# A change to a kernel

A Trainium2 kernel in Tile for eight cores. Each change is traced through the code before it is run; then its result is given, and at the end why.

## The inputs

From the reference program:

~~~python
kernel_name = 'mk_adj_ffn_d1_adj_r2_495cfe'
_drawn_inputs = setup_float32
def setup_float32(seed: int=0):
    np.random.seed(seed)
    _w = jnp.asarray
    def _rec_inputs():
        import jax
        import jax.numpy as jnp
        _gk = jax.random.key(0)
        x = 4.136e-05 + 0.9999 * jax.random.normal(jax.random.fold_in(_gk, 1), (2048, 256), jnp.float32)
        _a = jax.random.bernoulli(jax.random.fold_in(_gk, 2), 0.00195312, (2048, 2048))
        _a = jnp.logical_or(_a, jnp.swapaxes(_a, -1, -2))
        _af = _a.astype(jnp.float32)
        adj = _af
        return (x, adj)
    x, adj = _rec_inputs()
    def _L0_gnn_setup():
        import jax, jax.numpy as jnp
        import numpy as np
        N = 8192
        D_IN = 256
        D_OUT = 256
        AVG_DEG = 32.0
        key = jax.random.key(0)
        k1, k2, k3, k4 = jax.random.split(key, 4)
        p = AVG_DEG / N
        adjacency = (jax.random.uniform(k1, (N, N)) < p).astype(jnp.float32)
        adjacency = jnp.maximum(adjacency, adjacency.T)
        node_degree = jnp.sum(adjacency, axis=1, keepdims=True) + 1.0
        x = jax.random.normal(k2, (N, D_IN), dtype=jnp.float32)
        W = jax.random.normal(k3, (D_IN, D_OUT), dtype=jnp.float32) * (1.0 / np.sqrt(D_IN))
        b = jax.random.normal(k4, (D_OUT,), dtype=jnp.float32) * 0.01
        return {'x': x, 'adjacency': adjacency, 'node_degree': node_degree, 'W': W, 'b': b}
    _L0_gnn_all = _L0_gnn_setup()
    _L0_gnn_in = {k: v for k, v in _L0_gnn_all.items() if k in ('W', 'b')}
    del _L0_gnn_all
    def _L0_ffn_setup():
        import jax, jax.numpy as jnp
        import numpy as np
        E = 8
        K = 1
        D = 256
        I = 1024
        B, T = (2, 1024)
        key = jax.random.key(0)
        ks = jax.random.split(key, 7)
        s = 0.02
        x = jax.random.normal(ks[0], (B, T, D), jnp.float32)
        gate_w = jax.random.normal(ks[1], (E, D), jnp.float32) * s
        w1 = jax.random.normal(ks[2], (E, I, D), jnp.float32) * s
        w2 = jax.random.normal(ks[3], (E, D, I), jnp.float32) * s
        w3 = jax.random.normal(ks[4], (E, I, D), jnp.float32) * s
        sw1 = jax.random.normal(ks[5], (I, D), jnp.float32) * s
        sw2 = jax.random.normal(ks[6], (D, I), jnp.float32) * s
        return {'x': x, 'gate_w': gate_w, 'w1': w1, 'w2': w2, 'w3': w3, 'sw1': sw1, 'sw2': sw2}
    _L0_ffn_all = _L0_ffn_setup()
    _L0_ffn_in = {k: v for k, v in _L0_ffn_all.items() if k in ('gate_w', 'w1', 'w2', 'w3', 'sw1', 'sw2')}
    del _L0_ffn_all
    return {'x': x, 'adj': adj, 'L0_gnn_W': _L0_gnn_in['W'], 'L0_gnn_b': _L0_gnn_in['b'], 'L0_ffn_gate_w': _L0_ffn_in['gate_w'], 'L0_ffn_w1': _L0_ffn_in['w1'], 'L0_ffn_w2': _L0_ffn_in['w2'], 'L0_ffn_w3': _L0_ffn_in['w3'], 'L0_ffn_sw1': _L0_ffn_in['sw1'], 'L0_ffn_sw2': _L0_ffn_in['sw2']}
def setup_float32(seed=0):
    import zlib
    import numpy as np
    out = dict(_drawn_inputs(seed))
    spreads = {}
    factors = {'L0_gnn_b': 8.0}
    for name, (base, spread) in spreads.items():
        noise = np.random.default_rng([zlib.crc32(name.encode()), seed]).standard_normal(out[name].shape)
        drawn = base * np.exp(spread * noise) if base else spread * noise
        out[name] = jnp.asarray(drawn.astype(out[name].dtype))
    for name, factor in factors.items():
        out[name] = (out[name] * factor).astype(out[name].dtype)
    return out
def setup_inputs():
    return {k: jnp.asarray(v).astype(jnp.bfloat16) for k, v in setup_float32(0).items()}
~~~

## The kernel

This version passes the check below.

~~~python
import concourse.bass as bass
import concourse.tile as tile
from concourse import mybir
from concourse.replica_groups import get_cc_xor_peer_info
BF = mybir.dt.bfloat16
F16 = mybir.dt.float16
F32 = mybir.dt.float32
U32 = mybir.dt.uint32
I32 = mybir.dt.int32
ALU = mybir.AluOpType
ACT = mybir.ActivationFunctionType
ENG = mybir.EngineType
AX = mybir.AxisListType
GROUPS = [list(range(8))]
CORES = ("core_a", "core_b", "hbm")
E, D, I, CAP = 8, 256, 1024, 64
NS = E * CAP
EPS = 1e-5
GATHER = (0, 1, 2, 13)
LIM = (32, 64)
def input_shard_spec():
    return {
        "x": (CORES, None),
        "adj": (CORES, None),
        "L0_ffn_sw1": (CORES, None),
        "L0_ffn_sw2": (None, CORES),
    }
def kernel(tc, ins, outs):
    with (
        tc.sbuf_pool(name="cst", bufs=1) as cst,
        tc.sbuf_pool(name="wk", bufs=1) as wk,
        tc.sbuf_pool(name="rot", bufs=3) as rot,
        tc.tile_pool(name="dram", bufs=1, space=bass.MemoryType.DRAM) as dram,
        tc.psum_pool(name="ptr", bufs=3) as ptr,
        tc.psum_pool(name="pmm", bufs=5) as pmm,
        tc.manual_schedule(engines={ENG.PE, ENG.Activation, ENG.DVE, ENG.Pool, ENG.SP}),
    ):
        body(tc, ins, outs[0], cst, wk, rot, ptr, pmm, dram)
def body(tc, ins, out, cst, wk, rot, ptr, pmm, dram):
    nc = tc.nc
    V, A, P, G = nc.vector, nc.scalar, nc.tensor, nc.gpsimd
    def after(inst, other, why):
        tc.add_manual_dep(inst.ins, other.ins.name,
                          mybir.DependencyInfo(mybir.DependencyClass.Sync, mybir.DependencyReason.DATA), reason=why)
    yg = [wk.tile([128, 8, 128], BF, name=f"yg{r}{k}") for r in range(2) for k in range(2)]
    swg = [wk.tile([128, 8, 256], BF, name=f"swg{k}") for k in range(2)]
    recv = wk.tile([128, E, 2 * CAP], BF, name="recv")
    yr = [wk.tile([128, 1 + (c == 0), D], BF, name=f"yr{c}") for c in range(3)]
    ev = [wk.tile([128, 7, D], BF, name=f"ev{r}") for r in range(2)]
    shared = [t[:] for t in (*yg, *swg, recv, *yr, *ev)]
    with tc.collective(replica_groups=GROUPS, shared_outs=shared, sems=14) as cc:
        steps(tc, nc, ins, out, cst, wk, rot, ptr, pmm, dram, cc, yg, swg, recv, yr, ev, V, A, P, G, after)
def steps(tc, nc, ins, out, cst, wk, rot, ptr, pmm, dram, cc, yg, swg, recv, yr, ev, V, A, P, G, after):
    A.preload_act_table(ACT.Sqrt)
    xo = wk.tile([128, 2, D], BF, name="xo")
    nc.sync.dma_start(out=xo[:], in_=ins["x"].rearrange("(r p) d -> p r d", p=128))
    Wsb = cst.tile([128, 2, D], BF, name="Wsb")
    nc.sync.dma_start(out=Wsb[:], in_=ins["L0_gnn_W"].rearrange("(k p) n -> p k n", p=128))
    adjn = wk.tile([128, 2, 2048], BF, name="adjn")
    av = ins["adj"].rearrange("(r p) j -> p r j", p=128)
    gw = cst.tile([8, D], BF, name="gw")
    bB = cst.tile([128, D], BF, name="bB")
    gc = cst.tile([128, D], BF, name="gc")
    G.memset(gc[:], 0.0)
    for q in range(4):
        nc.sync.dma_start(out=adjn[:, :, 512 * q:512 * q + 512], in_=av[:, :, 512 * q:512 * q + 512])
    nc.sync.dma_start(out=bB[:], in_=ins["L0_gnn_b"][:].unsqueeze(0).to_broadcast([128, D]))
    nc.sync.dma_start(out=gw[:], in_=ins["L0_ffn_gate_w"][:, :])
    me = nc.sync.partition_id()
    ident = cst.tile([128, 128], BF, name="ident")
    ones = cst.tile([128, 128], BF, name="ones")
    tri = cst.tile([128, 128], BF, name="tri")
    neg = cst.tile([128, 128], BF, name="neg")
    epst = cst.tile([128, 1], F32, name="epst")
    V.memset(ones[:], 1.0)
    V.memset(neg[:], -1.0)
    V.memset(epst[:], EPS)
    G.affine_select(out=ident[:], in_=ones[:], compare_op=ALU.is_equal, fill=0.0, base=0,
                    pattern=[[-1, 128]], channel_multiplier=1)
    G.affine_select(out=tri[:], in_=ones[:], compare_op=ALU.is_gt, fill=0.0, base=0,
                    pattern=[[1, 128]], channel_multiplier=-1)
    key = cst.tile([128, 4, E, 16], F16, name="key")
    G.iota(key[:], pattern=[[16, 4], [256, E], [1, 16]], base=0, channel_multiplier=0,
           allow_small_or_imprecise_dtypes=True)
    io8 = cst.tile([128, 2, E], U32, name="io8")
    G.iota(io8[:], pattern=[[0, 2], [1, E]], base=0, channel_multiplier=0)
    key8 = cst.tile([128, E], BF, name="key8")
    G.iota(key8[:], pattern=[[2, E]], base=0, channel_multiplier=0, allow_small_or_imprecise_dtypes=True)
    kp = cst.tile([128, 4], F32, name="kp")
    G.iota(kp[:], pattern=[[16, 4]], base=0, channel_multiplier=1, allow_small_or_imprecise_dtypes=True)
    p16 = cst.tile([128, 4], I32, name="p16")
    G.iota(p16[:], pattern=[[0, 4]], base=0, channel_multiplier=1)
    mhalf = cst.tile([128, 2], F32, name="mhalf")
    G.memset(mhalf[:], -0.5)
    def stats(src, name):
        st = rot.tile([128, 2, 6], F32, name=name + "_st")
        mv = rot.tile([128, 2, 2], F32, name=name + "_mv")
        for k in range(2):
            V.bn_stats(out=st[:, k, :], in_=src[:, k, :])
        for k in range(2):
            V.bn_aggr(out=mv[:, k, :], in_=st[:, k, :])
        return mv
    adjT = wk.tile([128, 16, 256], BF, name="adjT")
    def adj_chunk(q):
        pt = ptr.tile([128, 4, 256], BF, name="pt")
        for k in range(4):
            j = 4 * q + k
            for r in range(2):
                P.transpose(pt[:, k, 128 * r:128 * r + 128], adjn[:, r, 128 * j:128 * j + 128], ident[:])
        (A.copy if q % 2 else V.tensor_copy)(out=adjT[:, 4 * q:4 * q + 4, :], in_=pt[:])
    def keep_warm(n):
        w = ptr.tile([128, 4, 128], F32, name="pt")
        P.matmul(w[:, 0:n], lhsT=ones[:], rhs=ones[:].unsqueeze(1).to_broadcast([128, n, 128]), start=True, stop=True)
    for _ in range(4):
        keep_warm(4)
    xT = wk.tile([128, 2, 2, 128], BF, name="xT")
    pt = ptr.tile([128, 2, 2, 128], BF, name="pt")
    for r in range(2):
        for m in range(2):
            P.transpose(pt[:, r, m, :], xo[:, r, 128 * m:128 * m + 128], ident[:])
    ncs = pmm.tile([128, D], F32, name="mm")
    for k in range(2):
        P.matmul(ncs[:], lhsT=neg[:], rhs=Wsb[:, k, :], start=k == 0, stop=k == 1)
    for r in range(2):
        A.copy(out=xT[:, r], in_=pt[:, r])
    mvx = stats(xo, "lno")
    ncb = wk.tile([128, D], F32, name="ncb")
    V.tensor_copy(out=ncb[:], in_=ncs[:])
    rsx = wk.tile([128, 2], F32, name="rsx")
    A.activation(rsx[:], mvx[:, :, 1], ACT.Sqrt, bias=epst[:])
    yo = [wk.tile([128, D], BF, name=f"yo{r}") for r in range(2)]
    yc = wk.tile([128, 2, D], F32, name="yc")
    yps = [pmm.tile([128, D], F32, name="mm") for r in range(2)]
    V.reciprocal(out=rsx[:], in_=rsx[:])
    held = []
    for r in range(2):
        for m in range(2):
            P.matmul(yps[r][:], lhsT=xT[:, r, m, :], rhs=Wsb[:, m, :], start=m == 0, stop=m == 1)
        for c in (slice(0, 128), slice(128, 256)) if r == 0 else (slice(0, 256),):
            V.scalar_tensor_tensor(out=yc[:, r, c], in0=ncb[:, c], scalar=mvx[:, r, 0:1], in1=yps[r][:, c],
                                   op0=ALU.mult, op1=ALU.add)
            held.append(A.mul(out=yo[r][:, c], in_=yc[:, r, c], mul=rsx[:, r:r + 1]))
    for k in range(4):
        inc = cc.remote_dma_broadcast_einops(yg[k][:], yo[k // 2][:, 128 * (k % 2):128 * (k % 2) + 128],
                                             remote_sem=cc.sems[GATHER[k]], repeat="R p f -> S p R f")
        cc.wait_inc(cc.sems[GATHER[k]], inc, acquire=[yg[k][:]])
    swo = [wk.tile([128, 256], BF, name=f"swo{k}") for k in range(2)]
    after(nc.sync.dma_start(out=swo[0][:], in_=ins["L0_ffn_sw1"][:, :]), held[1], "behind the gather")
    after(nc.sync.dma_start(out=swo[1][:].rearrange("p (k i) -> p k i", k=2),
                            in_=ins["L0_ffn_sw2"].rearrange("(k p) i -> p k i", p=128)), held[2], "behind the gather")
    w1n = wk.tile([128, 8, D], BF, name="w1n")
    w3n = wk.tile([128, 8, D], BF, name="w3n")
    w2n = wk.tile([128, 2, I], BF, name="w2n")
    mine = bass.ds(me, 1)
    for t, src in ((w1n, ins["L0_ffn_w1"][mine, :, :].rearrange("e (t p) d -> p (e t) d", p=128)),
                   (w3n, ins["L0_ffn_w3"][mine, :, :].rearrange("e (t p) d -> p (e t) d", p=128)),
                   (w2n, ins["L0_ffn_w2"][mine, :, :].rearrange("e (t p) i -> p (e t) i", p=128))):
        after(nc.sync.dma_start(out=t[:], in_=src), held[2], "weights behind the gather")
    gm = cst.tile([8, 1], F32, name="gm")
    gj = cst.tile([8, D], F32, name="gj")
    gT = cst.tile([128, 2, 8], BF, name="gT")
    gps = [pmm.tile([128, D], F32, name="mm") for r in range(2)]
    adj_chunk(0)
    adj_chunk(1)
    adj_chunk(2)
    for r in range(2):
        P.matmul(gps[r][:], lhsT=ident[:], rhs=yo[r][:], start=True, stop=False)
    adj_chunk(3)
    swT = wk.tile([128, 2, 256], BF, name="swT")
    def sw_turn():
        pt = ptr.tile([128, 2, 256], BF, name="pt")
        for k in range(2):
            for m in range(2):
                P.transpose(pt[:, k, 128 * m:128 * m + 128], swo[k][:, 128 * m:128 * m + 128], ident[:])
        A.copy(out=swT[:], in_=pt[:])
    def sw_gather(k):
        inc = cc.remote_dma_broadcast_einops(swg[k][:], swT[:, k, :], remote_sem=cc.sems[3 + 9 * k],
                                             repeat="R p f -> S p R f")
        cc.wait_inc(cc.sems[3 + 9 * k], inc, acquire=[swg[k][:]])
    deg = wk.tile([128, 2], F32, name="deg")
    rdeg = wk.tile([128, 2], F32, name="rdeg")
    junk = wk.tile([128, 2048], BF, name="junk")
    dg1 = wk.tile([128, 128], BF, name="dg1")
    yb = [wk.tile([128, D], BF, name=f"yb{r}") for r in range(2)]
    for r in range(2):
        G.tensor_tensor(out=yb[r][:], in0=yo[r][:], in1=bB[:], op=ALU.add)
    for r in range(2):
        V.tensor_scalar(out=junk[:], in0=adjn[:, r, :], scalar1=0.0, scalar2=0.0, op0=ALU.not_equal,
                        op1=ALU.add, accum_out=deg[:, r:r + 1])
        V.tensor_scalar(out=deg[:, r:r + 1], in0=deg[:, r:r + 1], scalar1=1.0, scalar2=None, op0=ALU.max)
        if r == 0:
            V.reciprocal(out=rdeg[:, r:r + 1], in_=deg[:, r:r + 1])
    V.tensor_scalar(out=dg1[:], in0=ident[:], scalar1=deg[:, 1:2], scalar2=None, op0=ALU.mult)
    V.reciprocal(out=rdeg[:, 1:2], in_=deg[:, 1:2])
    w1T = wk.tile([128, 2, I], BF, name="w1T")
    w3T = wk.tile([128, 2, I], BF, name="w3T")
    w2T = wk.tile([128, 8, D], BF, name="w2T")
    def w_turn(pt, w, k, half):
        for t in range(4):
            P.transpose(pt[:, 128 * t:128 * t + 128], (w1n, w3n)[w][:, 4 * half + t, 128 * k:128 * k + 128], ident[:])
    def w_up(w, k, half):
        pt = ptr.tile([128, 512], BF, name="pt")
        w_turn(pt, w, k, half)
        A.copy(out=(w1T, w3T)[w][:, k, 512 * half:512 * half + 512], in_=pt[:])
    def w_up_both(w, half):
        pt = pmm.tile([128, 2, 512], BF, name="mm")
        for k in range(2):
            w_turn(pt[:, k], w, k, half)
        return dict(out=(w1T, w3T)[w][:, :, 512 * half:512 * half + 512], in_=pt[:])
    def w_down(q, eng=A.copy):
        pt = ptr.tile([128, 2, D], BF, name="pt")
        for t in range(2):
            for k in range(2):
                i = 2 * q + t
                P.transpose(pt[:, t, 128 * k:128 * k + 128], w2n[:, k, 128 * i:128 * i + 128], ident[:])
        eng(out=w2T[:, 2 * q:2 * q + 2, :], in_=pt[:])
    ru = wk.tile([128, 2, D], BF, name="ru")
    x1 = wk.tile([128, 2, D], BF, name="x1")
    st = wk.tile([128, 2, 6], F32, name="lnh_st")
    mvh = wk.tile([128, 2, 2], F32, name="lnh_mv")
    x1T = wk.tile([128, 2, 2, 128], BF, name="x1T")
    rsh = wk.tile([128, 2], F32, name="rsh")
    vh = wk.tile([128, 2], F32, name="vh")
    nmr = wk.tile([128, 1], F32, name="nmr")
    lgs = wk.tile([128, 2, 8], F32, name="lgs")
    mx = wk.tile([128, 2, 8], F32, name="mx")
    ix = wk.tile([128, 2, 8], U32, name="ix")
    oh = wk.tile([128, 2, 8], BF, name="oh")
    slot = wk.tile([128, 2], F32, name="slot")
    ck = wk.tile([128, 2, 8], F32, name="ck")
    h = wk.tile([128, 2, D], BF, name="h")
    hT = wk.tile([128, 2, 256], BF, name="hT")
    S = [wk.tile([128, LIM[r] // 16, E, 16], BF, name=f"S{r}") for r in range(2)]
    def neighbours(r, k):
        for s in range(8):
            P.matmul(gps[r][:, 128 * k:128 * k + 128], lhsT=adjT[:, 2 * s + 1, 128 * r:128 * r + 128],
                     rhs=yg[2 + k][:, s, :], start=False, stop=s == 7 and k == 1 and r == 0)
    def first_half():
        for k, half in ((0, range(6)), (1, range(6)), (0, (6, 7)), (1, (6, 7))):
            for s in half:
                for r in range(2):
                    P.matmul(gps[r][:, 128 * k:128 * k + 128], lhsT=adjT[:, 2 * s, 128 * r:128 * r + 128],
                             rhs=yg[k][:, s, :], start=False, stop=False)
    def x1_turn(r):
        pt = ptr.tile([128, 2, 128], BF, name="pt")
        for m in range(2):
            P.transpose(pt[:, m, :], x1[:, r, 128 * m:128 * m + 128], ident[:])
        A.copy(out=x1T[:, r], in_=pt[:])
    gate = pmm.tile([128, 4, 8], F32, name="mm")
    lg, cn = gate[:, 0:2], gate[:, 2:4]
    def logits(r):
        for m in range(2):
            P.matmul(lg[:, r, :], lhsT=x1T[:, r, m, :], rhs=gT[:, m, :], start=m == 0, stop=m == 1)
    def counts(r):
        P.matmul(cn[:, r, :], lhsT=ones[:], rhs=key8[:], start=True, stop=False)
        if r:
            P.matmul(cn[:, r, :], lhsT=ones[:], rhs=oh[:, 0, :], start=False, stop=False)
        P.matmul(cn[:, r, :], lhsT=tri[:], rhs=oh[:, r, :], start=False, stop=True)
    def pick(r):
        V.scalar_tensor_tensor(out=ck[:, r, :], in0=cn[:, r, :], scalar=1.0, in1=oh[:, r, :], op0=ALU.mult,
                               op1=ALU.mult, accum_out=slot[:, r:r + 1])
    def spread(r):
        V.tensor_scalar(out=S[r][:], in0=key[:, :LIM[r] // 16], scalar1=slot[:, r:r + 1], scalar2=None,
                        op0=ALU.is_equal)
    def variance(r):
        V.tensor_scalar(out=vh[:, r:r + 1], in0=mvh[:, r, 1:2], scalar1=EPS, scalar2=None, op0=ALU.add)
        G.tensor_tensor(out=rsh[:, r:r + 1], in0=vh[:, r:r + 1], in1=mhalf[:, 0:1], op=ALU.pow)
    def onehot(r):
        V.tensor_tensor(out=oh[:, r, :], in0=io8[:, r, :], in1=ix[:, r, 0:1].to_broadcast([128, 8]), op=ALU.is_equal)
    first_half()
    A.preload_act_table(ACT.Gelu)
    A.activation(gj[:], gw[:], ACT.Identity, scale=-1.0 / D, accum_out=gm[:])
    A.activation(gc[0:8, :], gw[:], ACT.Identity, bias=gm[:])
    for r in range(2):
        for k in range(2):
            neighbours(r, k)
    P.matmul(gps[1][:], lhsT=dg1[:], rhs=yb[1][:], start=False, stop=True)
    V.scalar_tensor_tensor(out=ru[:, 0, :], in0=gps[0][:], scalar=rdeg[:, 0:1], in1=yb[0][:], op0=ALU.mult, op1=ALU.add)
    V.scalar_tensor_tensor(out=x1[:, 0, :], in0=ru[:, 0, :], scalar=0.0, in1=xo[:, 0, :], op0=ALU.max, op1=ALU.add)
    A.activation(ru[:, 1, :], gps[1][:], ACT.Relu, scale=rdeg[:, 1:2])
    V.bn_stats(out=st[:, 0, :], in_=x1[:, 0, :])
    V.bn_aggr(out=mvh[:, 0, :], in_=st[:, 0, :])
    variance(0)
    V.tensor_add(out=x1[:, 1, :], in0=ru[:, 1, :], in1=xo[:, 1, :])
    V.bn_stats(out=st[:, 1, :], in_=x1[:, 1, :])
    x1_turn(0)
    pt = ptr.tile([128, 2, 128], BF, name="pt")
    for m in range(2):
        P.transpose(pt[:, m, :], gc[:, 128 * m:128 * m + 128], ident[:])
    A.copy(out=gT[:], in_=pt[:, :, 0:8])
    sw_turn()
    sw_gather(0)
    later_a = w_up_both(0, 1)
    logits(0)
    x1_turn(1)
    w_up(0, 0, 0)
    w_up(0, 1, 0)
    V.tensor_copy(out=lgs[:, 0, :], in_=lg[:, 0, :])
    V.bn_aggr(out=mvh[:, 1, :], in_=st[:, 1, :])
    V.max(out=mx[:, 0, :], in_=lgs[:, 0, :])
    variance(1)
    G.tensor_scalar(out=h[:, 1, 0:128], in0=x1[:, 1, 0:128], scalar1=mvh[:, 1, 0:1], scalar2=rsh[:, 1:2],
                    op0=ALU.subtract, op1=ALU.mult)
    V.max_index(out=ix[:, 0, :], in_max=mx[:, 0, :], in_values=lgs[:, 0, :])
    logits(1)
    V.tensor_copy(out=lgs[:, 1, :], in_=lg[:, 1, :])
    onehot(0)
    V.max(out=mx[:, 1, :], in_=lgs[:, 1, :])
    later_b = w_up_both(1, 1)
    counts(0)
    V.tensor_scalar(out=h[:, 0, :], in0=x1[:, 0, :], scalar1=mvh[:, 0, 0:1], scalar2=rsh[:, 0:1],
                    op0=ALU.subtract, op1=ALU.mult)
    V.max_index(out=ix[:, 1, :], in_max=mx[:, 1, :], in_values=lgs[:, 1, :])
    V.scalar_tensor_tensor(out=nmr[:], in0=mvh[:, 1, 0:1], scalar=-1.0, in1=rsh[:, 1:2], op0=ALU.mult, op1=ALU.mult)
    A.activation(h[:, 1, 128:256], x1[:, 1, 128:256], ACT.Identity, bias=nmr[:], scale=rsh[:, 1:2])
    pick(0)
    onehot(1)
    later_c = w_up_both(1, 0)
    counts(1)
    spread(0)
    pick(1)
    spread(1)
    slotk = wk.tile([128, 2], F16, name="slotk")
    V.tensor_copy(out=slotk[:], in_=slot[:])
    slots = dram.tile([2, 128], F16, name="slots")
    slotB = wk.tile([128, 2, 128], F16, name="slotB")
    nc.sync.dma_start(out=slots[:].rearrange("r p -> p r"), in_=slotk[:])
    nc.sync.dma_start(out=slotB[:], in_=slots[:].unsqueeze(0).to_broadcast([128, 2, 128]))
    send = wk.tile([128, E, 2, CAP], BF, name="send")
    def dispatch(m, r, a, b):
        P.matmul(sp[m][:, a:b], lhsT=h[:, r, 128 * m:128 * m + 128], rhs=S[r][:, a:b], start=r == 0 or a > 0, stop=r == 1)
    pt = ptr.tile([128, 2, 256], BF, name="pt")
    for r in range(2):
        for m in range(2):
            P.transpose(pt[:, m, 128 * r:128 * r + 128], h[:, r, 128 * m:128 * m + 128], ident[:])
    A.copy(out=hT[:], in_=pt[:])
    sp = [pmm.tile([128, 4, E, 16], F32, name="mm") for m in range(2)]
    for m in range(2):
        dispatch(m, 0, 0, 2)
    for m in range(2):
        dispatch(m, 1, 0, 2)
        dispatch(m, 1, 2, 4)
    for m in range(2):
        (V.tensor_copy, A.copy)[m](out=send[:, :, m, :].rearrange("p e (t l) -> p t e l", l=16), in_=sp[m][:])
    rv, sv = recv[:], send[:].rearrange("p e m c -> p e (m c)")
    inc = cc.remote_dma_broadcast_einops(rv, sv, remote_sem=cc.sems[4], rearrange="R P S F -> S P R F")
    cc.wait_inc(cc.sems[4], inc, acquire=[rv])
    sw_gather(1)
    for late in (later_c, later_a, later_b):
        V.tensor_copy(**late)
    thr = wk.tile([128, 2], F32, name="thr")
    late = wk.tile([128, 2], F32, name="late")
    lm = wk.tile([128, 2, E], BF, name="lm")
    lmf = wk.tile([128, 2, E], F32, name="lmf")
    for r in range(2):
        V.tensor_scalar(out=thr[:, r:r + 1], in0=ix[:, r, 0:1], scalar1=256.0, scalar2=float(LIM[r]), op0=ALU.mult,
                        op1=ALU.add)
    V.tensor_tensor(out=late[:], in0=slot[:], in1=thr[:], op=ALU.is_ge)
    for r in range(2):
        V.tensor_scalar(out=lm[:, r, :], in0=oh[:, r, :], scalar1=late[:, r:r + 1], scalar2=None, op0=ALU.mult)
    V.tensor_copy(out=lmf[:], in_=lm[:])
    V.tensor_scalar(out=p16[:], in0=p16[:], scalar1=4, scalar2=None, op0=ALU.logical_shift_right)
    V.scalar_tensor_tensor(out=kp[:], in0=p16[:], scalar=240.0, in1=kp[:], op0=ALU.mult, op1=ALU.add)
    gs = wk.tile([128, 8, 256], BF, name="gs")
    for i in range(0, 8, 2):
        hp = ptr.tile([128, 2, 256], F32, name="pt")
        for v in range(2):
            for m in range(2):
                P.matmul(hp[:, v, :], lhsT=swg[0][:, i + v, 128 * m:128 * m + 128], rhs=hT[:, m, :],
                         start=m == 0, stop=m == 1)
        A.activation(gs[:, i:i + 2, :], hp[:], ACT.Gelu)
    A.preload_act_table(ACT.Silu)
    ha = wk.tile([128, 8, NS], BF, name="ha")
    rvv = recv[:].rearrange("p e (m t l) -> p m t e l", l=16, m=2)
    ST = wk.tile([128, 6, 128], BF, name="ST")
    op = [None, None]
    def shared_down(r):
        op[r] = ptr.tile([128, D], F32, name="pt")
        if r:
            P.matmul(op[r][:], lhsT=ident[:], rhs=x1[:, r, :], start=True, stop=False)
        for i in range(8):
            P.matmul(op[r][:], lhsT=gs[:, i, 128 * r:128 * r + 128], rhs=swg[1][:, i, :], start=r == 0 and i == 0,
                     stop=False)
    def down(t):
        yp = pmm.tile([128, D], F32, name="mm")
        for i in range(8):
            P.matmul(yp[:], lhsT=ha[:, i, 128 * t:128 * t + 128], rhs=w2T[:, i, :], start=i == 0, stop=i == 7)
        return yp
    w_down(0, V.tensor_copy)
    rank8 = cst.tile([1, E], F32, name="rank8")
    G.iota(rank8[:], pattern=[[-1, E]], base=E, channel_multiplier=0, allow_small_or_imprecise_dtypes=True)
    tj = wk.tile([128, E, 2, 16], BF, name="tj")
    tn = wk.tile([128, 1], F32, name="tn")
    tnb = wk.tile([128, 1], BF, name="tnb")
    hit = wk.tile([1, 1 + E], F32, name="hit")
    hits = wk.tile([1, 2], F32, name="hits")
    which = wk.tile([1, E], F32, name="which")
    some = wk.tile([1, 1], I32, name="some")
    nli = wk.tile([1, 3 + E], I32, name="nli")
    for i in range(8):
        hh = pmm.tile([128, 2, 256], F32, name="mm")
        for v, w in enumerate((w1T, w3T)):
            for m in range(2):
                P.matmul(hh[:, v, :], lhsT=w[:, m, 128 * i:128 * i + 128], rhs=rvv[:, m, 0:2],
                         start=m == 0, stop=m == 1)
        if i == 0:
            V.tensor_scalar(out=tj[:], in0=recv[:].rearrange("p e (m c) -> p e m c", m=2)[:, :, :, 48:64], scalar1=0.0,
                            scalar2=0.0, op0=ALU.not_equal, op1=ALU.add, accum_out=tn[:])
            V.tensor_copy(out=tnb[:], in_=tn[:])
        s1 = rot.tile([128, 256], BF, name="s1")
        A.activation(s1[:], hh[:, 0, :], ACT.Silu)
        V.tensor_mul(out=ha[:, i, 0:256], in0=s1[:], in1=hh[:, 1, :])
        if i % 2 and i > 1:
            w_down(i // 2)
        if i == 4:
            nl = pmm.tile([128, 1 + E], F32, name="mm")
            P.matmul(nl[:, 0:1], lhsT=ones[:], rhs=tnb[:], start=True, stop=True)
            for r in range(2):
                P.matmul(nl[:, 1:1 + E], lhsT=ones[:], rhs=lm[:, r, :], start=r == 0, stop=r == 1)
            V.tensor_scalar(out=hit[:], in0=nl[0:1, :], scalar1=0.0, scalar2=None, op0=ALU.is_gt)
        if i == 5:
            V.tensor_reduce(out=hits[:, 0:1], in_=hit[:], axis=AX.X, op=ALU.add)
        if i == 6:
            V.tensor_copy(out=some[:], in_=hits[:, 0:1])
    V.tensor_tensor(out=hits[:, 1:2], in0=hits[:, 0:1], in1=hit[:, 0:1], op=ALU.subtract)
    V.tensor_copy(out=nli[:, 2:3], in_=hit[:, 0:1])
    V.tensor_tensor(out=hit[:, 1:1 + E], in0=hit[:, 1:1 + E], in1=rank8[:], op=ALU.mult)
    V.tensor_copy(out=nli[:, 1:2], in_=hits[:, 1:2])
    V.max(out=which[:], in_=hit[:, 1:1 + E])
    V.tensor_scalar(out=nli[:, 3:3 + E], in0=which[:], scalar1=-1.0, scalar2=float(E), op0=ALU.mult, op1=ALU.add)
    for r in range(2):
        for t in range(LIM[r] // 16):
            V.tensor_scalar(out=ST[:, 2 * r + t, :], in0=slotB[:, r, :], scalar1=kp[:, t:t + 1], scalar2=None,
                            op0=ALU.is_equal)
    shared_down(0)
    ys = [wk.tile([128, 1 + (c == 0), D], BF, name=f"ys{c}") for c in range(3)]
    G.memset(ys[2][:], 0.0)
    A.copy(out=ys[0][:, 0, :], in_=down(0)[:])
    some = nc.values_load(some[:], min_val=0, max_val=E + 1)
    A.copy(out=ys[0][:, 1, :], in_=down(1)[:])
    def back(c):
        inc = cc.remote_dma_broadcast_einops(yr[c][:], ys[c][:], remote_sem=cc.sems[5 + c],
                                             rearrange="R (S a) t c -> S (R a) t c")
        cc.wait_inc(cc.sems[5 + c], inc, acquire=[yr[c][:]])
    back(0)
    fn = [wk.tile([128, 8, D], BF, name=f"fn{k}") for k in range(2)]
    f2 = wk.tile([128, 2, I], BF, name="f2")
    fT = [wk.tile([128, 2, I], BF, name=f"fT{k}") for k in range(2)]
    f2T = wk.tile([128, 8, D], BF, name="f2T")
    fh = wk.tile([128, 8, 256], BF, name="fh")
    def up(t):
        for i in range(0, 8, 2):
            hh = pmm.tile([128, 2, 2, 128], F32, name="mm")
            for v, w in enumerate((w1T, w3T)):
                for j in range(2):
                    for m in range(2):
                        P.matmul(hh[:, v, j, :], lhsT=w[:, m, 128 * (i + j):128 * (i + j) + 128], rhs=rvv[:, m, t],
                                 start=m == 0, stop=m == 1)
            s1 = rot.tile([128, 2, 128], BF, name="s1")
            A.activation(s1[:], hh[:, 0], ACT.Silu)
            V.tensor_mul(out=ha[:, i:i + 2, 128 * t:128 * t + 128], in0=s1[:], in1=hh[:, 1])
    with tc.If(some > 0):
        last = nc.values_load(nli[:, 2:3], min_val=0, max_val=1)
        with tc.If(last > 0):
            up(3)
            A.copy(out=ys[2][:, 0, :], in_=down(3)[:])
        local = nc.values_load(nli[:, 1:2], min_val=0, max_val=E)
        with tc.If(local > 0):
            with tc.For_i(0, local) as n:
                e = nc.values_load(nli[:, bass.ds(n + 3, 1)], min_val=0, max_val=E - 1)
                one = bass.ds(e, 1)
                for k, name in enumerate(("L0_ffn_w1", "L0_ffn_w3")):
                    nc.sync.dma_start(out=fn[k][:], in_=ins[name][one, :, :].rearrange("e (t p) d -> p (e t) d", p=128))
                nc.sync.dma_start(out=f2[:], in_=ins["L0_ffn_w2"][one, :, :].rearrange("e (t p) i -> p (e t) i", p=128))
                with tc.For_i(0, 2) as half:
                    for q in range(4):
                        ts, cs = bass.ds(half * 4 + q, 1), bass.ds(half * 512 + 128 * q, 128)
                        for k in range(2):
                            pt = pmm.tile([128, 2, 128], BF, name="mm")
                            for m in range(2):
                                P.transpose(pt[:, m, :], fn[k][:, ts, 128 * m:128 * m + 128].rearrange("p a b -> p (a b)"),
                                            ident[:])
                            A.copy(out=fT[k][:, :, cs], in_=pt[:])
                        pt = pmm.tile([128, D], BF, name="mm")
                        for m in range(2):
                            P.transpose(pt[:, 128 * m:128 * m + 128], f2[:, m, cs], ident[:])
                        V.tensor_copy(out=f2T[:, ts, :].rearrange("p a b -> p (a b)"), in_=pt[:])
                with tc.For_i(0, 2) as half:
                    for q in range(4):
                        ts, cs = bass.ds(half * 4 + q, 1), bass.ds(half * 512 + 128 * q, 128)
                        hh = pmm.tile([128, 2, 256], F32, name="mm")
                        for k in range(2):
                            for m in range(2):
                                P.matmul(hh[:, k, :], lhsT=fT[k][:, m, cs], rhs=hT[:, m, :], start=m == 0, stop=m == 1)
                        s1 = rot.tile([128, 256], BF, name="s1")
                        A.activation(s1[:], hh[:, 0, :], ACT.Silu)
                        V.tensor_mul(out=fh[:, ts, :].rearrange("p a b -> p (a b)"), in0=s1[:], in1=hh[:, 1, :])
                for r in range(2):
                    yp = pmm.tile([128, D], F32, name="mm")
                    for i in range(8):
                        P.matmul(yp[:], lhsT=fh[:, i, 128 * r:128 * r + 128], rhs=f2T[:, i, :], start=i == 0,
                                 stop=i == 7)
                    V.scalar_tensor_tensor(out=x1[:, r, :], in0=yp[:], scalar=lmf[:, r, one], in1=x1[:, r, :],
                                           op0=ALU.mult, op1=ALU.add)
    back(2)
    up(2)
    o = [wk.tile([128, D], BF, name=f"o{r}") for r in range(2)]
    NEAR = 3
    def deliver(r):
        for arm in tc.SwitchCoreId([ENG.Pool], n=128):
            rank = arm.logical % 8
            peers = [get_cc_xor_peer_info(arm.logical - rank + s, s) for s in range(1, 8)]
            groups = ((peers[:NEAR], slice(0, NEAR), 9), (peers[NEAR:], slice(NEAR, 7), 10)) if r else ((peers, slice(0, 7), 8),)
            if rank:
                to = peers[rank - 1]
                cc.remote_dma(ev[r][:, rank - 1, :], o[r][:], remote_sem=cc.sems[groups[r and rank > NEAR][2]],
                              pid=to.peer_pid, routing_id=to.peer_routing_id, dma_engine_mask=to.peer_dma_mask,
                              local_sem=None if r else cc.sems[11])
                if r:
                    cc.wait_inc(cc.sems[11], to.peer_dma_mask.bit_count(), acquire_for_writing=[o[0][:]],
                                block_collective=True)
            else:
                for ps, ranks, sem in groups:
                    cc.wait_inc(cc.sems[sem], sum(p.peer_dma_mask.bit_count() for p in ps), acquire=[ev[r][:, ranks]])
    for t in range(2):
        P.matmul(op[0][:], lhsT=ST[:, t, :], rhs=yr[0][:, t, :], start=False, stop=t == 1)
    V.tensor_add(out=o[0][:], in0=op[0][:], in1=x1[:, 0, :])
    deliver(0)
    A.copy(out=ys[1][:, 0, :], in_=down(2)[:])
    back(1)
    shared_down(1)
    for t in (0, 1, 3, 2):
        P.matmul(op[1][:], lhsT=ST[:, 2 + t, :], rhs=yr[(0, 0, 1, 2)[t]][:, t % 2 if t < 2 else 0, :], start=False,
                 stop=t == 2)
    A.copy(out=o[1][:], in_=op[1][:])
    deliver(1)
    ov = out.rearrange("(e r p) d -> r p e d", p=128, r=2)
    with tc.If(me == 0):
        for r in range(2):
            nc.sync.dma_start(out=ov[r][:, 0, :], in_=o[r][:])
            for a, b in (((0, 7),), ((0, NEAR), (NEAR, 7)))[r]:
                nc.sync.dma_start(out=ov[r][:, 1 + a:1 + b, :], in_=ev[r][:, a:b, :])
~~~

## The check

Each version is built for the chip and then run in the instruction-level simulator with its race detector on. The run must end, and the outputs must be finite and agree with the reference within bounds. A version can fail by a data race, a semaphore race, a deadlock, NaN or inf, wrong values, a read of memory that it has not written, or a refusal by the build. The simulator fills memory that was never written with NaN and refuses most reads of bytes that still belong to an earlier tile. Tile gives a tile its slot at its first write; tiles of one tag take their slots in the order in which the code first writes them, while other ready work may be reordered; a deadlock over slots is found when the kernel is built.

## Change 1, to the kernel above

~~~diff
--- before.py
+++ after.py
@@ -167,12 +167,6 @@
         P.matmul(gps[r][:], lhsT=ident[:], rhs=yo[r][:], start=True, stop=False)
     adj_chunk(3)
     swT = wk.tile([128, 2, 256], BF, name="swT")
-    def sw_turn():
-        pt = ptr.tile([128, 2, 256], BF, name="pt")
-        for k in range(2):
-            for m in range(2):
-                P.transpose(pt[:, k, 128 * m:128 * m + 128], swo[k][:, 128 * m:128 * m + 128], ident[:])
-        A.copy(out=swT[:], in_=pt[:])
     def sw_gather(k):
         inc = cc.remote_dma_broadcast_einops(swg[k][:], swT[:, k, :], remote_sem=cc.sems[3 + 9 * k],
                                              repeat="R p f -> S p R f")
@@ -190,22 +184,25 @@
         V.tensor_scalar(out=deg[:, r:r + 1], in0=deg[:, r:r + 1], scalar1=1.0, scalar2=None, op0=ALU.max)
         if r == 0:
             V.reciprocal(out=rdeg[:, r:r + 1], in_=deg[:, r:r + 1])
-    V.tensor_scalar(out=dg1[:], in0=ident[:], scalar1=deg[:, 1:2], scalar2=None, op0=ALU.mult)
-    V.reciprocal(out=rdeg[:, 1:2], in_=deg[:, 1:2])
     w1T = wk.tile([128, 2, I], BF, name="w1T")
     w3T = wk.tile([128, 2, I], BF, name="w3T")
     w2T = wk.tile([128, 8, D], BF, name="w2T")
     def w_turn(pt, w, k, half):
         for t in range(4):
             P.transpose(pt[:, 128 * t:128 * t + 128], (w1n, w3n)[w][:, 4 * half + t, 128 * k:128 * k + 128], ident[:])
-    def w_up(w, k, half):
+    def w_up(w, k, half, later=False):
         pt = ptr.tile([128, 512], BF, name="pt")
         w_turn(pt, w, k, half)
-        A.copy(out=(w1T, w3T)[w][:, k, 512 * half:512 * half + 512], in_=pt[:])
-    def w_up_both(w, half):
+        turned = dict(out=(w1T, w3T)[w][:, k, 512 * half:512 * half + 512], in_=pt[:])
+        if later:
+            return turned
+        A.copy(**turned)
+    def w_up_both(w, half, between=lambda: None):
         pt = pmm.tile([128, 2, 512], BF, name="mm")
         for k in range(2):
             w_turn(pt[:, k], w, k, half)
+            if k == 0:
+                between()
         return dict(out=(w1T, w3T)[w][:, :, 512 * half:512 * half + 512], in_=pt[:])
     def w_down(q, eng=A.copy):
         pt = ptr.tile([128, 2, D], BF, name="pt")
@@ -276,31 +273,43 @@
             neighbours(r, k)
     P.matmul(gps[1][:], lhsT=dg1[:], rhs=yb[1][:], start=False, stop=True)
     V.scalar_tensor_tensor(out=ru[:, 0, :], in0=gps[0][:], scalar=rdeg[:, 0:1], in1=yb[0][:], op0=ALU.mult, op1=ALU.add)
+    V.tensor_scalar(out=dg1[:], in0=ident[:], scalar1=deg[:, 1:2], scalar2=None, op0=ALU.mult)
     V.scalar_tensor_tensor(out=x1[:, 0, :], in0=ru[:, 0, :], scalar=0.0, in1=xo[:, 0, :], op0=ALU.max, op1=ALU.add)
+    V.reciprocal(out=rdeg[:, 1:2], in_=deg[:, 1:2])
+    P.matmul(gps[1][:], lhsT=dg1[:], rhs=yb[1][:], start=False, stop=True)
     A.activation(ru[:, 1, :], gps[1][:], ACT.Relu, scale=rdeg[:, 1:2])
     V.bn_stats(out=st[:, 0, :], in_=x1[:, 0, :])
     V.bn_aggr(out=mvh[:, 0, :], in_=st[:, 0, :])
+    V.tensor_add(out=x1[:, 1, :], in0=ru[:, 1, :], in1=xo[:, 1, :])
     variance(0)
-    V.tensor_add(out=x1[:, 1, :], in0=ru[:, 1, :], in1=xo[:, 1, :])
     V.bn_stats(out=st[:, 1, :], in_=x1[:, 1, :])
-    x1_turn(0)
-    pt = ptr.tile([128, 2, 128], BF, name="pt")
+    pw = ptr.tile([128, 2, 256], BF, name="pt")
+    def sw_turn(k):
+        for m in range(2):
+            P.transpose(pw[:, k, 128 * m:128 * m + 128], swo[k][:, 128 * m:128 * m + 128], ident[:])
+    sw_turn(0)
+    pt = ptr.tile([128, 4, 128], BF, name="pt")
     for m in range(2):
-        P.transpose(pt[:, m, :], gc[:, 128 * m:128 * m + 128], ident[:])
-    A.copy(out=gT[:], in_=pt[:, :, 0:8])
-    sw_turn()
+        P.transpose(pt[:, m, :], x1[:, 0, 128 * m:128 * m + 128], ident[:])
+    for m in range(2):
+        P.transpose(pt[:, 2 + m, :], gc[:, 128 * m:128 * m + 128], ident[:])
+    A.copy(out=x1T[:, 0], in_=pt[:, 0:2])
+    A.copy(out=gT[:], in_=pt[:, 2:4, 0:8])
+    sw_turn(1)
+    A.copy(out=swT[:], in_=pw[:])
     sw_gather(0)
-    later_a = w_up_both(0, 1)
-    logits(0)
-    x1_turn(1)
-    w_up(0, 0, 0)
-    w_up(0, 1, 0)
+    def second_row():
+        x1_turn(1)
+        logits(0)
+    later_a = w_up_both(0, 1, second_row)
     V.tensor_copy(out=lgs[:, 0, :], in_=lg[:, 0, :])
     V.bn_aggr(out=mvh[:, 1, :], in_=st[:, 1, :])
     V.max(out=mx[:, 0, :], in_=lgs[:, 0, :])
     variance(1)
     G.tensor_scalar(out=h[:, 1, 0:128], in0=x1[:, 1, 0:128], scalar1=mvh[:, 1, 0:1], scalar2=rsh[:, 1:2],
                     op0=ALU.subtract, op1=ALU.mult)
+    w_up(0, 0, 0)
+    w10 = w_up(0, 1, 0, later=True)
     V.max_index(out=ix[:, 0, :], in_max=mx[:, 0, :], in_values=lgs[:, 0, :])
     logits(1)
     V.tensor_copy(out=lgs[:, 1, :], in_=lg[:, 1, :])
@@ -308,15 +317,18 @@
     V.max(out=mx[:, 1, :], in_=lgs[:, 1, :])
     later_b = w_up_both(1, 1)
     counts(0)
-    V.tensor_scalar(out=h[:, 0, :], in0=x1[:, 0, :], scalar1=mvh[:, 0, 0:1], scalar2=rsh[:, 0:1],
-                    op0=ALU.subtract, op1=ALU.mult)
-    V.max_index(out=ix[:, 1, :], in_max=mx[:, 1, :], in_values=lgs[:, 1, :])
     V.scalar_tensor_tensor(out=nmr[:], in0=mvh[:, 1, 0:1], scalar=-1.0, in1=rsh[:, 1:2], op0=ALU.mult, op1=ALU.mult)
     A.activation(h[:, 1, 128:256], x1[:, 1, 128:256], ACT.Identity, bias=nmr[:], scale=rsh[:, 1:2])
+    A.copy(**w10)
+    V.max_index(out=ix[:, 1, :], in_max=mx[:, 1, :], in_values=lgs[:, 1, :])
+    V.tensor_scalar(out=h[:, 0, 0:128], in0=x1[:, 0, 0:128], scalar1=mvh[:, 0, 0:1], scalar2=rsh[:, 0:1],
+                    op0=ALU.subtract, op1=ALU.mult)
+    onehot(1)
+    V.tensor_scalar(out=h[:, 0, 128:256], in0=x1[:, 0, 128:256], scalar1=mvh[:, 0, 0:1], scalar2=rsh[:, 0:1],
+                    op0=ALU.subtract, op1=ALU.mult)
     pick(0)
-    onehot(1)
+    counts(1)
     later_c = w_up_both(1, 0)
-    counts(1)
     spread(0)
     pick(1)
     spread(1)
@@ -387,6 +399,7 @@
             P.matmul(yp[:], lhsT=ha[:, i, 128 * t:128 * t + 128], rhs=w2T[:, i, :], start=i == 0, stop=i == 7)
         return yp
     w_down(0, V.tensor_copy)
+    w_down(1)
     rank8 = cst.tile([1, E], F32, name="rank8")
     G.iota(rank8[:], pattern=[[-1, E]], base=E, channel_multiplier=0, allow_small_or_imprecise_dtypes=True)
     tj = wk.tile([128, E, 2, 16], BF, name="tj")
@@ -410,7 +423,7 @@
         s1 = rot.tile([128, 256], BF, name="s1")
         A.activation(s1[:], hh[:, 0, :], ACT.Silu)
         V.tensor_mul(out=ha[:, i, 0:256], in0=s1[:], in1=hh[:, 1, :])
-        if i % 2 and i > 1:
+        if i % 2 and i > 3:
             w_down(i // 2)
         if i == 4:
             nl = pmm.tile([128, 1 + E], F32, name="mm")
~~~

### Trace

1. The hunks, in order.
 - a) `sw_turn()` over both `k` is removed (a `ptr` tile, `swo`, `swT`).
 - b) The write of `dg1` and the reciprocal into `rdeg[:, 1:2]` leave the degree block. `w_up` gains `later`, and `w_up_both` gains a callback `between` after its `k == 0` half.
 - c) After the neighbour sums, the write of `dg1` and the reciprocal reappear among the row 0 instructions, followed by an added `P.matmul(gps[1][:], lhsT=dg1[:], ...)`. `variance(0)` moves below the `tensor_add`.
 - d) `pw` is turned in two parts, and one `pt` of [128, 4, 128] holds the turns of `x1` row 0 and of `gc`. `second_row` runs inside `later_a`. The `w_up` pair moves down, its second copy held as `w10`.
 - e) `h[:, 0]` is computed in two halves. `nmr`, `onehot(1)`, `pick(0)`, `counts(1)` and `later_c` are reordered.
 - f) `w_down(1)` moves ahead of the expert loop, and the loop's condition becomes `i > 3`.

2. Hunk a with hunk d: does every call of `sw_turn` still find a definition? The old call is gone. The new `def sw_turn(k)` stands directly before `sw_turn(0)`, and `pw` is bound on the line above it. Four transposes fill `pw`, k = 0 then k = 1, each 128 columns of BF. The tile is 2 * 256 * 2 = 1024 bytes, half a bank. `A.copy(out=swT[:], in_=pw[:])` follows `sw_turn(1)`, and `sw_gather(0)` follows that copy. `swT` therefore has a full writer before its first read.

3. Hunk b, the moved `dg1`. Who writes `dg1` before its first reader? After the change the lines run in this order:
 - `dg1 = wk.tile([128, 128], BF, name="dg1")`, which allocates and writes nothing;
 - the degree block, which now writes only `deg` and `rdeg[:, 0:1]`;
 - `first_half()` and the four `neighbours(r, k)` calls, which write `gps`;
 - `P.matmul(gps[1][:], lhsT=dg1[:], rhs=yb[1][:], start=False, stop=True)`, an unchanged context line that the diff does not remove;
 - `V.scalar_tensor_tensor(out=ru[:, 0, :], ...)`;
 - `V.tensor_scalar(out=dg1[:], in0=ident[:], scalar1=deg[:, 1:2], ...)`, the first and only write of `dg1`;
 - the row 0 `x1` instruction and the reciprocal;
 - the added `P.matmul(gps[1][:], lhsT=dg1[:], rhs=yb[1][:], start=False, stop=True)`.
 The first matmul reads all 128 by 128 elements of `dg1` as the stationary operand before any instruction has written one of them.

4. Could scheduling put the write ahead of that read? Dependencies are tracked in the order of the code, so the later `tensor_scalar` is a write after the read and has to wait for the matmul. Freedom to reorder ready work does not turn a later write into the producer of an earlier read. Could another name have filled those bytes? `dg1` has its own name in `wk` with `bufs=1`, and no other line of the kernel mentions it as an output. `G.memset(gc[:], 0.0)` concerns another tile. The slot comes at the first write, so at this read the tile does not even own one. The read is of memory never written.

5. What would follow if the read were let through? Unwritten SBUF is NaN in the simulator, and the product would put NaN into `gps[1]`. The second matmul has `start=False`, so on a chip it adds to what stands there. `A.activation(ru[:, 1, :], gps[1][:], ACT.Relu, ...)` then reads it. Even with harmless bytes, the term would be present beside the intended one. These are consequences of the same line; the illegal read is met earlier.

6. The reciprocal: is `rdeg[:, 1:2]` written before its reader? `V.reciprocal(out=rdeg[:, 1:2], ...)` stands above the `A.activation` with `scale=rdeg[:, 1:2]`, its first reader. That closes.

7. Hunk c, `variance(0)` after `V.tensor_add`: it reads `mvh[:, 0, 1:2]`, written by the `bn_aggr` above it, and the add reads `ru[:, 1, :]` from the activation. Both sources precede.

8. Hunk d, `ptr` with three slots. The first writes come as `pw`, `pt` (four turns), the `x1_turn(1)` tile, the `w_up(0, 0, 0)` tile, the `w10` tile. `pw` ends at the `swT` copy and `pt` at the `gT` copy; both precede the later tiles on the Scalar queue and wait on nothing later. `w10` is held until `A.copy(**w10)`, with two slots left. The next `ptr` tile is the one for `hT`, written after that copy in the text. No cycle is visible.

9. In the shared `pt`, `A.copy(out=x1T[:, 0], in_=pt[:, 0:2])` comes after all four transposes, and `pt[:, 2:4, 0:8]` yields [128, 2, 8], the shape of `gT`. The Trainium skill's PSUM page says a PE transpose of 2-byte elements overwrites and never accumulates, so the transposes do not disturb each other's data.

10. `w_up_both(0, 1, second_row)`: `later_a` takes its `pmm` slot at the `k == 0` turns. `x1_turn(1)` then writes a `ptr` tile, and `logits(0)` writes `gate` for the first time. Later_a before gate is the old first-write order too. `logits(0)` reads `x1T[:, 0]` and `gT`, both copied above. The five `pmm` slots held `ncs`, two `yps` and two `gps`; the first three are released before this point, so `later_a`, `gate` and `later_b` fit. `later_c` needs `gps[0]`, read by the `ru` row 0 instruction already.

11. Hunk e: `counts(1)` reads `oh` rows 0 and 1. `onehot(1)` now precedes it and comes after `V.max_index(out=ix[:, 1, :], ...)`. `pick(0)` reads `cn` row 0 before `counts(1)` issues its `start=True` into that bank, and Tile serialises the two engines on one bank. `nmr` needs `rsh[:, 1:2]` from `variance(1)`, already issued. The two halves of `h[:, 0]` cover columns 0 to 255.

12. Hunk f: the loop now turns `w_down(2)` at i = 5 and `w_down(3)` at i = 7. With 0 and 1 in front, `w2T` is filled for 0 to 7 before `down(0)`.

13. Weighing. The one fault is the leftover diagonal matmul, which reads `dg1` ahead of its only write; it stands on every schedule. It should be met first as a read of a tile never written. NaN in `gps[1]` ranks second, and a doubled diagonal term third. The forecast is a failure by an unwritten read.

Verdict before the run: it reads memory that it has not written, or goes out of bounds (chance of passing: 2 in 100).

### Result

The version read memory that it had not written, or went out of bounds.

~~~text
concourse.bass_interp.WorkerFailure: Worker process crashed during simulation: 4 (exit code 1), 7 (exit code 1), 8 (exit code 1)
Worker 4 raised RuntimeError: Attempt to read data for sbuf tensor dg1_283 (id: 56) accessed memory that's uninitialized
(The other workers' errors are in this exception's `raised`, and on stderr.)
~~~

## Trying a fix

Step 3 found this fault: worker 4's message names dg1_283, the tile dg1, as sbuf data read while uninitialized. The reader is the context matmul kept above the moved tensor_scalar. That copy must go, since the change already supplies its replacement below the write.

~~~diff
--- before.py
+++ after.py
@@ -272,5 +272,4 @@
         for k in range(2):
             neighbours(r, k)
-    P.matmul(gps[1][:], lhsT=dg1[:], rhs=yb[1][:], start=False, stop=True)
     V.scalar_tensor_tensor(out=ru[:, 0, :], in0=gps[0][:], scalar=rdeg[:, 0:1], in1=yb[0][:], op0=ALU.mult, op1=ALU.add)
     V.tensor_scalar(out=dg1[:], in0=ident[:], scalar1=deg[:, 1:2], scalar2=None, op0=ALU.mult)
~~~

With the early copy gone, dg1 has its one full write before its one reader, and the diagonal term enters gps[1] once, closing the group before the Relu. No tile or slot is added. The remaining risk is a fault hidden so far in the reordered turns: three ptr slots for pw, pt, the x1 row 1 tile, one w_up tile and w10, and the pmm order. Both counts close, so a pass is expected. Chance of passing: 91 in 100.

The patched version passed the check.

The pass confirms that the leftover read was the only fault the check met, and that the forecast's slot counts close in the check; the patched version was not run on a chip. The patch cures the fault: it adds no order and gives up no part of the change. The reordered turns, the split `h` and the moved `w_down(1)` passed together, so none is proven alone. The code shows no other place to mend.

## Why change 1 failed

The rule comes from the check: a plain matmul's read of SBUF bytes that were never written is refused, and by the dependency rule of step 4 a later write cannot supply them. Before the change, the write of `dg1` in the degree block stood above this matmul and protected it.

A chip would be harmed as well, unless the leftover bytes happened to be zero (not run). By the Trainium skill's PSUM page, a matmul without `first_mm` adds where the bit is set, and the earlier `gps[1]` matmuls set those bits. The product of leftover bytes would therefore enter `gps[1]` and reach `ru` row 1.

The trace in hindsight. The forecast was right, by the real cause. Step 3 decided it, and step 4 rightly shut out reordering; the message confirms the unwritten read.

Step 3 is false in a detail: the degree block "now writes only `deg` and `rdeg[:, 0:1]`", while it also writes `junk`. Step 13 is false in "a doubled diagonal term": the leftover matmul adds leftover bytes times `yb[1]`, which doubles the term only if those bytes already equal `dg1`. Step 5 has the same flaw in "the term would be present beside the intended one": what stands beside it is that product of leftover bytes.

The pass of the patched version also settles, for the check, the doubts closed in steps 8, 10 and 11 over slots and order.

To carry over. When a change moves a tile's only write later, check that no reader of the tile, often an unchanged context line, still stands above it. Where the change also adds a copy of the reader after the write, the old reader has to be removed.
